# A change to a kernel

A Trainium2 kernel in raw Bass. Each change is traced through the code before it is run; then its result is given, and at the end why.

## The inputs

The reference program's inputs, by name, type and shape:

~~~text
x: float32 [16, 256, 256]
ctx_1024: float32 [16, 256, 256]
fside_BxSxS_0: float32 [16, 256, 256]
mask_Bx1x1xS2_ik0: int32 [16, 1, 1, 256]
mask_Bx16xSxS_bk1: bool [16, 16, 256, 256]
L0_attn_Wq: float32 [256, 256]
L0_attn_Wk: float32 [256, 256]
L0_attn_Wv: float32 [256, 256]
L0_attn_Wo: float32 [256, 256]
L0_xattn_Wq: float32 [256, 256]
L0_xattn_bq: float32 [256]
L0_xattn_Wk: float32 [256, 256]
L0_xattn_bk: float32 [256]
L0_xattn_Wv: float32 [256, 256]
L0_xattn_bv: float32 [256]
L0_xattn_Wo: float32 [256, 256]
L0_xattn_bo: float32 [256]
L0_ffn_w_router: float32 [256, 64]
L0_ffn_b_router: float32 [64]
L0_ffn_we_gate: float32 [64, 256, 128]
L0_ffn_we_up: float32 [64, 256, 128]
L0_ffn_we_down: float32 [64, 128, 256]
L0_ffn_ws_gate: float32 [256, 128]
L0_ffn_ws_up: float32 [256, 128]
L0_ffn_ws_down: float32 [128, 256]
L1_attn_Wq: float32 [256, 256]
L1_attn_bq: float32 [256]
L1_attn_Wk: float32 [256, 256]
L1_attn_bk: float32 [256]
L1_attn_Wv: float32 [256, 256]
L1_attn_bv: float32 [256]
L1_attn_Wo: float32 [256, 256]
L1_attn_bo: float32 [256]
L1_xattn_Wq: float32 [1024, 256]
L1_xattn_bq: float32 [1024]
L1_xattn_Wk: float32 [1024, 256]
L1_xattn_bk: float32 [1024]
L1_xattn_Wgk: float32 [1024, 256]
L1_xattn_bgk: float32 [1024]
L1_xattn_Wv: float32 [1024, 256]
L1_xattn_bv: float32 [1024]
L1_xattn_Wgv: float32 [1024, 256]
L1_xattn_bgv: float32 [1024]
L1_xattn_Wo: float32 [256, 1024]
L1_xattn_bo: float32 [256]
L1_ffn_gate_w: float32 [8, 256]
L1_ffn_w1: float32 [8, 1024, 256]
L1_ffn_w2: float32 [8, 256, 1024]
~~~

## The kernel

This version passes the check below. Parts that the changes do not touch are left out, as marked.

~~~python
from contextlib import ExitStack
import concourse.bass as bass
from concourse import mybir
F32 = mybir.dt.float32
BF16 = mybir.dt.bfloat16
F16 = mybir.dt.float16
F32R = mybir.dt.float32r
I32 = mybir.dt.int32
U32 = mybir.dt.uint32
U8 = mybir.dt.uint8
ACT = mybir.ActivationFunctionType
ALU = mybir.AluOpType
AX = mybir.AxisListType
P = 128
B, S, D = 16, 256, 256
H = 16
TT = S // P
DC = D // P
# ... lines 19 to 25 left out
PLAN_BLOCKS = {"L0_ffn": 160, "L1_ffn": 39}
# ... lines 27 to 46 left out
class KeyValues:
# ... lines 48 to 60 left out
    def sb(self, ctx, name, shape, dt=F32):
        return ctx.enter_context(self.nc.sbuf_tensor(f"{self.tag}_{name}", shape, dt))
    def sem(self, name):
        self.sems.append(self.nc.alloc_semaphore(name=f"{self.tag}_{name}"))
        return self.sems[-1]
# ... lines 66 to 114 left out
    def list_pool(self, pool, begun):
        def split_weight(i):
            pool.wait_ge(self.w_rounded, i + 1)
            pool.tensor_tensor(self.w_lo[i][:, :, :], self.stages[i], self.w_hi[i][:, :, :].bitcast(F32), ALU.subtract).then_inc(self.w_split, 1)
        def split_sources(j):
            pool.wait_ge(self.lx_rounded, j + 1)
            pool.tensor_tensor(self.lx_lo[j % 2][0][:, :, :], self.raws[j % 2][0], self.lx_hi[j % 2][0][:, :, :].bitcast(F32), ALU.subtract)
            pool.tensor_tensor(self.lx_lo[j % 2][1][:, :, :], self.raws[j % 2][1], self.lx_hi[j % 2][1][:, :, :].bitcast(F32), ALU.subtract).then_inc(self.lx_split, 1)
# ... lines 123 to 130 left out
    def list_scalar(self, act):
        act.sem_inc(self.lk_taken, self.RING)
        for r in range(self.RING):
            act.sem_inc(self.lk_kept[r], 16)
# ... lines 135 to 251 left out
    def scalar(self, act):
        act.sem_inc(self.k_taken, self.RING)
        for r in range(self.RING):
            act.sem_inc(self.k_kept[r], 16)
# ... lines 256 to 288 left out
    def begin_values(self, dve):
        dve.sem_inc(self.v_taken, self.RING)
        for r in range(self.RING):
            dve.sem_inc(self.v_kept[r], 16)
    def split_weight(self, dve, i):
        dve.wait_ge(self.w_rounded, i + 1)
        dve.tensor_tensor(self.w_lo[i][:, :, :], self.w[i - 2][:, :, :], self.w_hi[i][:, :, :].bitcast(F32), ALU.subtract).then_inc(self.w_split, 1)
    def split_sources(self, dve, i):
# ... lines 297 to 299 left out
        dve.tensor_tensor(self.x_lo[u][1][:, :, :], self.x[u][1][:, :, :], self.x_hi[u][1][:, :, :].bitcast(F32), ALU.subtract).then_inc(self.x_split, 1)
# ... lines 301 to 308 left out
def wide_attention_phase(nc, c, x_res, ident, ins, kv):
# ... lines 310 to 312 left out
    with ExitStack() as ctx:
        def sb(name, shape, dt=F32):
            return ctx.enter_context(nc.sbuf_tensor(f"{n_}_{name}", shape, dt))
        own_sems = []
        def sem(name):
            own_sems.append(nc.alloc_semaphore(name=f"{n_}_{name}"))
            return own_sems[-1]
        s_ps = [ctx.enter_context(nc.psum_tensor(f"{n_}_scores{i}", [P, 2, c.keys], F32)) for i in range(2)]
        t_ps = [ctx.enter_context(nc.psum_tensor(f"{n_}_turned{i}", [P, 512], F32)) for i in range(2)]
# ... lines 322 to 394 left out
        def exists(b):
            return not isinstance(b, int) or 0 <= b < B
# ... lines 397 to 410 left out
        with nc.Block() as block:
            @block.sync
            def _(sp):
# ... lines 414 to 425 left out
                def next_mask(b, s):
                    ahead, s_ahead = later(b, s, 2)
                    if exists(ahead):
                        sp.wait_ge(m_ready, ahead * NS + s_ahead + 1)
                        sp.sem_inc(mask_tick, 1)
# ... lines 431 to 440 left out
                def body(b, u):
                    for g in range(PAIRS):
                        next_mask(b, g * TT)
                        if exists(b + 1):
                            if not (isinstance(b, int) and b == -1 and g < KR):
                                sp.wait_ge(k_split, b * PAIRS + g + KR + 1)
                            if g == 0 and not (isinstance(b, int) and b == -1):
                                sp.wait_ge(a_ready[BANK[O7]], made(b, O7))
                                sp.sem_inc(values_tick, 1)
# ... lines 450 to 455 left out
            def _(pool):
                def rest_of_keys(b, g):
                    if exists(b):
                        pool.wait_ge(k_rounded, b * PAIRS + g + 1)
                        pool.tensor_tensor(kT[1][:, g % KR, :], k_raw[:, g % KR, :], kT[0][:, g % KR, :].bitcast(F32), ALU.subtract).then_inc(k_split, 1)
# ... lines 461 to 475 left out
                def body(b, u):
                    for s in range(NS):
                        if exists(b):
                            pool.wait_ge(r_ready, b * NS + s + 1)
                            pool.tensor_tensor(p[:, s % 4, :, :], p[:, s % 4, :, :], rsum[:, s % 2, :, None].to_broadcast([P, 2, c.keys]), ALU.mult).then_inc(n_ready, 1)
# ... lines 481 to 488 left out
            def _(dve):
                for k in range(2):
                    dve.sem_inc(a_free[k], 1)
# ... lines 492 to 519 left out
                def a_bank(b, use):
# ... lines 521 to 523 left out
                    dve.sem_inc(a_free[BANK[use]], 1)
# ... lines 525 to 535 left out
                def rest_of_rows(b):
# ... lines 537 to 539 left out
                    if rows is not None:
                        dve.tensor_tensor(zT[1][:, :, :], rows[:, :].rearrange("p (g q) -> p g q", q=S), zT[0][:, :, :].bitcast(F32), ALU.subtract).then_inc(a_free[BANK[Z]], 1)
                def rest_of_values(b, use, u):
# ... lines 543 to 545 left out
                    if rows is not None:
                        slot = y_slot(use, u)
                        dve.tensor_tensor(yT[1][:, slot, :], rows[:, 0:S], yT[0][:, slot, :].bitcast(F32), ALU.subtract).then_inc(a_free[BANK[use]], 1)
                def rest_of_query_weights():
                    dve.wait_ge(w_rounded, 1)
                    dve.scalar_tensor_tensor(wq[1][:, :, :], raw_wq, c.scale, wq[0][:, :, :].bitcast(F32), ALU.mult, ALU.subtract).then_inc(w_split, 1)
                def rest_of_output_weights():
                    dve.wait_ge(w_rounded, 2)
                    dve.tensor_tensor(wo[1][:, :, :], raw_wo, wo[0][:, :, :].bitcast(F32), ALU.subtract).then_inc(w_split, 1)
# ... lines 555 to 643 left out
            def _(pe):
# ... lines 645 to 673 left out
                def output_rows(step, u, t, first):
                    b = step + of(OUT)
                    if not exists(b):
                        if (t, first) == (0, 0):
                            pe.wait_ge(a_free[BANK[OUT]], emptied(step, OUT) - 1)
                            pe.sem_inc(a_ready[BANK[OUT]], 1)
# ... lines 680 to 693 left out
                def use_bank(step, use, u):
                    b = step + of(use)
                    k = BANK[use]
                    if not exists(b):
                        pe.wait_ge(a_free[k], emptied(step, use) - 1)
                        pe.sem_inc(a_ready[k], 1)
# ... lines 700 to 711 left out
                    if use == O0:
                        pe.wait_ge(v_in[u], b // 2 * 16 + 16 if isinstance(b, int) else (b - u) * 8 + 16)
# ... lines 714 to 745 left out
def narrow_attention_phase(nc, c, x_res, ident, ins, x_rest):
# ... lines 747 to 749 left out
    with ExitStack() as ctx:
        def sb(name, shape, dt=F32):
            return ctx.enter_context(nc.sbuf_tensor(f"{n}_{name}", shape, dt))
        own_sems = []
        def sem(name):
            own_sems.append(nc.alloc_semaphore(name=f"{n}_{name}"))
            return own_sems[-1]
        bank = [ctx.enter_context(nc.psum_tensor(f"{n}_bank{i}", [P, 512], F32)) for i in range(8)]
# ... lines 758 to 857 left out
        def exists(b):
            return not isinstance(b, int) or 0 <= b < B
# ... lines 860 to 872 left out
        def hold(eng, b, g):
            if exists(b) and c.held:
# ... lines 875 to 877 left out
                eng.sem_inc(hold_tick, 1)
                eng.affine_select(blocks, blocks, [[0, 2 * TT], [1, P]], ALU.is_ge, 0.0, base=0, channel_multiplier=-1).then_inc(p_held, 1)
        with nc.Block() as block:
# ... lines 881 to 895 left out
            def _(pool):
# ... lines 897 to 921 left out
                def key_bias(b):
                    if exists(b):
# ... lines 924 to 929 left out
                        pool.tensor_tensor(bkk[:, :, :], bk[:, None, :].to_broadcast([P, TT, D]), kept[:, :, None].to_broadcast([P, TT, D]), ALU.mult).then_inc(bkk_ready, 1)
                def split_weights():
                    for i, (key, w) in enumerate((("wq", wq), ("wk", wk), ("wv", wv), ("wo", wo))):
                        pool.wait_ge(w_rounded, i + 1)
                        pool.tensor_tensor(split[key][1][:, :, :], w[:, :, :], split[key][0][:, :, :].bitcast(F32), ALU.subtract).then_inc(w_split, 1)
                def split_source(b, u):
                    if exists(b):
                        pool.wait_ge(src_rounded, b + 1)
                        pool.tensor_tensor(src_of[u][1][:, :, :], srcT[u][:, :, :], src_of[u][0][:, :, :].bitcast(F32), ALU.subtract).then_inc(src_split, 1)
                def rope(b, raw, raw_ready, padded, padded_ready):
                    if exists(b):
# ... lines 941 to 946 left out
                        for t in range(TT):
                            for to, of in ((slice(0, half), slice(half, c.dk)), (slice(half, c.dk), slice(0, half))):
                                pool.tensor_tensor(s[:, t, :, to], r[:, t, :, of], sin[:, t, None, to].to_broadcast([P, H, half]), ALU.mult)
                            pool.tensor_tensor(m[:, t, :, :], r[:, t, :, :], cos[:, t, None, :].to_broadcast([P, H, c.dk]), ALU.mult)
# ... lines 951 to 976 left out
            def _(dve):
                for k in range(2):
                    dve.sem_inc(a_free[k], 1)
                dve.sem_inc(s_taken, FREE)
                dve.sem_inc(t_taken, FREE)
                def statistics(b):
                    if exists(b):
                        if x_rest and not (isinstance(b, int) and b < FIRST):
                            dve.wait_ge(x_rest, 16)
                        for t in range(TT):
                            dve.bn_stats(stats[:, t, :], x_res[:, bass.ds(b * TT + t, 1), :])
# ... lines 988 to 991 left out
                def normalise(b, u):
                    if exists(b):
                        dve.wait_ge(rstd_ready, b + 1)
                        for t in range(TT):
                            e = dve.tensor_scalar(z[u][:, t, :], x_res[:, bass.ds(b * TT + t, 1), :], mv[:, t, 0:1], rstd[:, t:t + 1], ALU.subtract, ALU.mult)
# ... lines 997 to 1000 left out
                if c.keymask:
                    dve.tensor_scalar(keep[:, :, :], mask_i[:, :, :], 0, None, ALU.not_equal)
                    dve.tensor_scalar(drop[:, :, :], mask_i[:, :, :], 0, MASKED / c.scale, ALU.is_equal, ALU.mult).then_inc(keep_ready, 1)
                dve.wait_ge(gp_set, 12 if c.keymask else 11)
                def maxima(b, g):
                    if exists(b):
                        for h in (2 * g, 2 * g + 1):
                            dve.wait_ge(s_full, b * H + h + 1)
                            scores = s_ps[SLOT[h]]
                            if c.causal:
                                dve.tensor_reduce(mp[:, 0, h, MAX:MAX + 1], scores[:, 0:P], AX.X, ALU.max, negate=True)
                                e = dve.tensor_reduce(mp[:, 1, h, MAX:MAX + 1], scores[:, P:3 * P], AX.X, ALU.max, negate=True)
                            else:
                                e = dve.tensor_reduce(mp[:, :, h, MAX], scores[:, :].rearrange("p (t k) -> p t k", k=S), AX.X, ALU.max, negate=True)
# ... lines 1015 to 1021 left out
                def a_bank(step, use):
# ... lines 1023 to 1025 left out
                    dve.sem_inc(a_free[use % 2], 1)
                def by_head(ap):
                    return ap.rearrange("p t (h d) -> p t h d", d=c.dk)
                def take_rows(step, use, bias, out, raw=None, raw_ready=None, padded_ready=None):
                    b = step + OF[use]
                    if raw is not None and exists(b) and not (isinstance(b, int) and b == 0):
# ... lines 1032 to 1044 left out
                def take_kept_keys(step):
# ... lines 1046 to 1052 left out
                    for t in range(TT):
                        e = dve.scalar_tensor_tensor(kp[:, t, :, 0:c.dk], by_head(rows)[:, t], kept[:, t:t + 1], by_head(bkk[:, :, :])[:, t], ALU.mult, ALU.add)
                    e.then_inc(a_free[K1 % 2], 1)
                def take_rest(step, use, pieces, rounded):
# ... lines 1057 to 1060 left out
                    if rows is not None:
                        dve.tensor_tensor(pieces[1][:, :, :], rows[:, :].rearrange("p (g q) -> p g q", q=S), pieces[0][:, :, :].bitcast(F32), ALU.subtract).then_inc(a_free[use % 2], 1)
                def divide(step):
# ... lines 1064 to 1070 left out
                    for t in range(TT):
                        dve.tensor_tensor(yn[:, t, :].rearrange("p (h d) -> p h d", d=c.dk), tiles[t][:, :, 0:c.dk],
                                          rsum[:, t, :, None].to_broadcast([P, H, c.dk]), ALU.mult).then_inc(a_free[(YT0, YT1)[t] % 2], 1)
# ... lines 1074 to 1110 left out
            def _(act):
# ... lines 1112 to 1116 left out
                def copy_out(step, use, dst):
# ... lines 1118 to 1120 left out
                    else:
                        act.sem_inc(a_free[use % 2], 1)
# ... lines 1123 to 1126 left out
                def round_source(b, u):
                    if exists(b):
                        act.wait_ge(src_in[u], src_count(b, u))
                        if not (isinstance(b, int) and b < 2):
# ... lines 1131 to 1156 left out
            def _(pe):
                def pair_of_heads(b, u, g):
# ... lines 1159 to 1175 left out
                    pe.sem_inc(tick, 1)
# ... lines 1177 to 1202 left out
                def use_bank(step, u, use):
                    b = step + OF[use]
                    k = use % 2
                    if not exists(b):
                        pe.wait_ge(a_free[k], emptied(step, use) - 1)
                        pe.sem_inc(a_ready[k], 1)
# ... lines 1209 to 1226 left out
                    if use == Q1 and isinstance(step, int) and step == -2:
                        pe.wait_ge(loaded, 16 * len(loads))
                        pe.wait_ge(gp_set, 12 if c.keymask else 11)
                    if use in (Q1, K1, V1):
                        pe.wait_ge(a_free[Z % 2], emptied(b - 2, Z))
                        if isinstance(b, int) and b == 0:
# ... lines 1233 to 1248 left out
                    if use == OUT:
                        if isinstance(b, int) and b == 0:
# ... lines 1251 to 1253 left out
                    if use in (Y0, Y1):
                        pe.sem_inc(tick, 1)
# ... lines 1256 to 1261 left out
                    elif use in (Q1, K1, V1, OUT):
# ... lines 1263 to 1271 left out
                    elif use in (Q2A, Q2B, K2A, K2B):
# ... lines 1273 to 1277 left out
                    elif use in (M0, M1):
# ... lines 1279 to 1282 left out
                    elif use in (Y0, Y1):
                        values = v[b % 2 if isinstance(b, int) else (u if use == Y0 else 1 - u)]
# ... lines 1285 to 1304 left out
def expert_phase(nc, layer, x_res, ident, ins, zs, ys, kv_task, out):
    moe0 = layer == "L0_ffn"
# ... lines 1307 to 1311 left out
    NF = F // P
    RB = S
    NB = PLAN_BLOCKS[layer]
    U = 5 if moe0 else 2
# ... lines 1316 to 1320 left out
    ROW = D if moe0 else D + E
    with ExitStack() as ctx:
        def sb(name, shape, dt=F32):
            return ctx.enter_context(nc.sbuf_tensor(f"{n}_{name}", shape, dt))
        own_sems = []
        def sem(name):
            own_sems.append(nc.alloc_semaphore(name=f"{n}_{name}"))
            return own_sems[-1]
        bank = [ctx.enter_context(nc.psum_tensor(f"{n}_bank{i}", [P, 512], F32)) for i in range(8)]
        t_ps, y_ps, h_ps = bank[0:2], bank[2:4], bank[4:8]
# ... lines 1331 to 1360 left out
        iota = rb("iota", [P, max(P, 2 * NB)], F16)
        token = rb("token", [P, TILES])
        filler = rb("filler", [P, 2 * NB])
# ... lines 1364 to 1422 left out
        with nc.Block() as block:
            @block.sync
            def _(sp):
                for dst, key in rloads:
                    sp.dma_start(dst[:], ins[key]).then_inc(loaded, 16)
                with sp.Fori(0, B // 2, 1) as pair:
                    for u in range(2):
                        sp.wait_ge(z_ready, pair * 2 + u + 1)
                        sp.dma_start(zs[:, 0:D].rearrange("(b t p) d -> b p t d", t=TT, p=P)[bass.ds(pair * 2 + u, 1)].rearrange("b p t d -> p (b t) d"), z[u][:, :, :]).then_inc(z_kept[u], 16)
# ... lines 1432 to 1436 left out
            def _(pool):
# ... lines 1438 to 1446 left out
                def shared_form(b):
                    pool.wait_ge(s_gated, b + 2)
                    pool.tensor_tensor(s_part[:, :], s_both[:, 0, :], s_sig[:, :], ALU.mult)
                    pool.drain()
                    pool.wait_ge(s_down, b + 1)
                    pool.tensor_tensor(s_hid[:, :], s_part[:, :], s_both[:, 1, :], ALU.mult).then_inc(s_formed, 1)
# ... lines 1453 to 1455 left out
                def weigh(b):
                    pool.wait_ge(chosen_ready, b + 1)
                    pool.tensor_tensor(gate[:, b * TT:(b + 1) * TT, :], chosen[b % 2][:, :, :], sc2[b % 2][:, :, :], ALU.mult).then_inc(sc_used, 1)
                def put(b):
                    pool.wait_ge(numbered, b + 1)
                    pool.tensor_tensor(place[:, b * TT:(b + 1) * TT, :], before_me[b % 2][:, :, :], chosen[b % 2][:, :, :], ALU.mult).then_inc(placed, 1)
# ... lines 1462 to 1473 left out
            def _(dve):
                dve.sem_inc(t_act, 1)
                dve.sem_inc(sc_used, 2)
                dve.sem_inc(placed, 2)
                if moe0:
                    for q in (s_gated, s_formed, s_down, s_taken, s_added):
                        dve.sem_inc(q, 1)
# ... lines 1481 to 1488 left out
                def normalise(seq):
# ... lines 1490 to 1493 left out
                    for t in range(TT):
                        e = dve.tensor_scalar(z[seq % 2][:, t, :], x_res[:, seq * TT + t, :], mv[:, t, 0:1], rstd[:, t:t + 1], ALU.subtract, ALU.mult)
# ... lines 1496 to 1507 left out
                def choose(b):
                    dve.wait_ge(sc_ready, b + 1)
                    if moe0:
# ... lines 1511 to 1522 left out
                        dve.tensor_tensor(msk[:, :, :].rearrange("p t (g e) -> p (t g) e", e=8), swb[:, :, :].rearrange("p t (g e) -> p (t g) e", e=8),
                                          left[:, :, :].rearrange("p t g -> p (t g)")[:, :, None].to_broadcast([P, TT * 8, 8]), ALU.mult)
# ... lines 1525 to 1554 left out
            def _(act):
# ... lines 1556 to 1567 left out
                def shared_take(b):
                    act.wait_ge(s_down, b + 2)
                    act.wait_ge(s_added, b + 1)
                    act.activation(s_y[:, :, :], y_ps[0][:, :].rearrange("p (t d) -> p t d", d=D), ACT.Copy).then_inc(s_taken, 1)
# ... lines 1572 to 1580 left out
            def _(pe):
# ... lines 1582 to 1602 left out
                def shared_down(b):
                    if moe0:
                        pe.wait_ge(s_formed, b + 2)
                        pe.wait_ge(s_taken, b + 1)
                        for t in range(TT):
                            e = pe.matmul(y_ps[0][:, t * D:(t + 1) * D], s_hid[:, t * P:(t + 1) * P], ws2[:, :], start=True, stop=True)
# ... lines 1609 to 1626 left out
        def sb(name, shape, dt=F32):
            return bctx.enter_context(nc.sbuf_tensor(f"{n}_{name}", shape, dt))
        NH, LISTED, RING = 2 * NB, TILES * K, 8
# ... lines 1630 to 1658 left out
        if moe0:
# ... lines 1660 to 1663 left out
            w2 = [w[:, DC * W1:].rearrange("p (f d) -> p f d", d=D) for w in w_all]
        else:
            w1 = [sb(f"w1_{i}", [P, DC, W1]) for i in range(U)]
            w2 = [sb(f"w2_{i}", [P, NF, D]) for i in range(U)]
        xin_flat = sb("xin", [P, U * TT * ROW])
        xin = [xin_flat[:, i * TT * ROW:(i + 1) * TT * ROW].rearrange("p (t d) -> p t d", d=ROW) for i in range(U)]
        PIECES = 1 if moe0 else 2
        TYPE = F32 if moe0 else F32R
        xT = [[sb(f"xT{i}_{p}", [P, DC, RB], TYPE) for p in range(PIECES)] for i in range(2)]
        hid = [[sb(f"hid{i}_{p}", [P, NF, RB], TYPE) for p in range(PIECES)] for i in range(2)]
        if not moe0:
            w1_of = [[sb(f"w1_{i}_{p}", [P, DC, W1], F32R) for p in range(2)] for i in range(2)]
            w2_of = [[sb(f"w2_{i}_{p}", [P, NF, D], F32R) for p in range(2)] for i in range(2)]
            w1_rounded = sem("w1_rounded")
            w2_rounded = sem("w2_rounded")
            w1_split = sem("w1_split")
# ... lines 1680 to 1686 stand in the diff
        if keys:
            by_chunk = "p (c n) -> p c n"
            keys.begin_list(bctx, bank[0:4], [xin_flat[:, 0:DC * keys.inner].rearrange(by_chunk, c=DC), w_flat[:, 0:DC * keys.inner].rearrange(by_chunk, c=DC)],
                            [[yo[0][:, :, :], yo[1][:, :, :]], [yo[2][:, :, :], yo[3][:, :, :]]])
        x_in = [sem(f"x_in{i}") for i in range(U)]
        w1_in = [sem(f"w1_in{i}") for i in range(WR if moe0 else U)]
        w2_in = [sem(f"w2_in{i}") for i in range(U)]
        y_out = [sem(f"y_out{i}") for i in range(U)]
# ... lines 1695 to 1701 left out
        TURNED0, XT0, H0, HID0, Y0, YO0 = U, 2, HP * U, HP * 2, U, 2
        GROUPS = (NB + G - 1) // G
# ... lines 1704 to 1706 left out
        def number_of(g, c):
            return g * G + c
        def round_of(g, c):
            return g * (G // U) + c // U
        def exists(g, c):
            return not isinstance(g, int) or 0 <= g * G + c < NB
        def owners(c):
            return 2 if moe0 and c % PART == PART - 1 else 1
        def row_block(g, c):
            if not moe0:
                return number_of(g, c)
# ... lines 1718 to 1723 left out
        def w_ring(c, h):
            return LOADS.index((c % G, h)) % WR if moe0 else c % U
# ... lines 1726 to 1728 left out
        def rows_of(rows, g, c):
            if isinstance(g, int):
                return rows[row_block(g, c) * RB:(row_block(g, c) + 1) * RB, :].rearrange("(p t) d -> p t d", t=TT)
            return rows.rearrange("(g p t) d -> g p t d", t=TT, p=P)[bass.ds(row_block(g, c), 1)].rearrange("g p t d -> p (g t) d")
        def expert(eng, g, c, h=0):
# ... lines 1734 to 1736 left out
            return eng.value_load(block_expert[0:1, bass.ds(at, 1)], min_val=0, max_val=E - 1)
# ... lines 1738 to 1746 left out
        with nc.Block() as block:
            @block.sync
            def _(sp):
                def load_w1(g, c):
                    if exists(g, c):
                        ex = expert(sp, g, c)
                        sp.wait_ge(w1_split, number_of(g, c) + 1)
                        sp.dma_start(w1[c % U][:, :, :], ins["w1"][bass.ds(ex, 1), :, :].rearrange("e p (c f) -> p (e c) f", c=DC)).then_inc(w1_in[c % U], 16)
                def load_w2(g, c):
                    if exists(g, c):
                        ex = expert(sp, g, c)
                        sp.wait_ge(w2_split, number_of(g, c) + 1)
                        sp.dma_start(w2[c % U][:, :, :], ins["w2"][bass.ds(ex, 1), :, :].rearrange("e p (f d) -> p (e f) d", d=D)).then_inc(w2_in[c % U], 16)
                def load_both(g, i):
                    c, h = LOADS[i]
                    ex = expert(sp, g, c, h)
                    if not (isinstance(g, int) and g == 0 and i < WR):
                        freed = i - WR
                        earlier = number_of(g + freed // len(LOADS), LOADS[freed][0])
                        sp.wait_ge(y_ready, Y0 + earlier + 1)
                    sp.dma_start(w_all[i % WR], ins["w"][bass.ds(ex, 1), :, :].rearrange("e p f -> p (e f)")).then_inc(w1_in[i % WR], 16)
                def load_first():
# ... lines 1769 to 1772 left out
                    else:
                        for c in range(U):
                            load_w1(0, c)
                            load_w2(0, c)
                        load_w1(0, U)
# ... lines 1778 to 1781 left out
                def body(g, c):
                    load_w1(g, c + U + 1)
                    load_w2(g, c + U)
# ... lines 1785 to 1791 left out
                    over_blocks(sp, body)
            @block.gpsimd
            def _(pool):
                def fetch(j):
                    if j < NB:
                        pool.wait_ge(turned, j + 1)
                        if not moe0:
                            pool.wait_ge(own_taken, j + 1)
# ... lines 1800 to 1809 stand in the diff
                        if j == 0:
                            pool.wait_ge(out_begun, 16)
                            pool.wait_ge(list_ready, 2)
                        else:
                            pool.wait_ge(y_out[(j - 1) % U], 32 * ((j - 1) // U + 1))
# ... lines 1815 to 1822 stand in the diff
                if not moe0:
                    pool.wait_ge(gates_kept, 16)
                for j in range(4):
                    fetch(j)
# ... lines 1827 to 1833 stand in the diff
            def _(pe):
                def turn(g, c):
                    if exists(g, c):
                        pe.wait_ge(x_in[c % U], round_of(g, c) * 32 + 32)
                        pe.wait_ge(xT_ready, number_of(g, c) + 1)
                        for cc in range(DC):
                            for t in range(TT):
                                e = pe.transpose(t_ps[c % 2][:, cc * S + t * P:cc * S + (t + 1) * P], xin[c % U][:, t, cc * P:(cc + 1) * P], ident[:, :])
# ... lines 1842 to 1848 left out
                def hidden(g, c):
                    if exists(g, c):
                        j = number_of(g, c)
# ... lines 1852 to 1862 left out
                                w = [w1[w_ring(c, h)]] if moe0 else w1_of[c % 2]
                                for u in range(2):
                                    for cc in range(DC):
                                        rows = slice((2 * q + u) * P, (2 * q + u + 1) * P)
                                        e = product(out[:, u * RB + h * wide:u * RB + (h + 1) * wide], [p[:, cc, rows] for p in w],
                                                    [p[:, cc, h * wide:(h + 1) * wide] for p in xT[c % 2]], cc == 0, cc == DC - 1)
                            e.then_inc(h_ready, 1)
                def down(g, c):
                    if exists(g, c):
                        j = number_of(g, c)
                        pe.wait_ge(hid_ready, HID0 + j * HP + HP)
                        if not moe0:
                            pe.wait_ge(w2_split, 2 + j + 1)
                        pe.wait_ge(yo_ready, j + 1)
                        for t in range(TT):
                            w = [w2[w_ring(c, t % owners(c))]] if moe0 else w2_of[c % 2]
                            for f in range(NF):
                                e = product(y_ps[c % 2][:, t * D:(t + 1) * D], [p[:, f, t * P:(t + 1) * P] for p in hid[c % 2]], [p[:, f, :] for p in w], f == 0, f == NF - 1)
                        e.then_inc(y_ready, 1)
                pe.wait_ge(owner_ready, 1)
                for i in range(2):
                    e = pe.matmul(h_ps[3][0:1, i * P:(i + 1) * P], owner[:, i:i + 1], ident[:, :], start=True, stop=True, skip_group_check=True)
                e.then_inc(owner_ps, 1)
# ... lines 1886 to 1902 left out
            def _(act):
                def copy_turned(g, c):
                    if exists(g, c):
                        j = number_of(g, c)
# ... lines 1907 to 1909 left out
                def activate(g, c):
                    if exists(g, c):
                        j = number_of(g, c)
# ... lines 1913 to 1921 left out
                def round_w1(g, c):
                    if exists(g, c) and not moe0:
                        j = number_of(g, c)
                        act.wait_ge(w1_in[c % U], round_of(g, c) * 16 + 16)
                        act.wait_ge(h_ready, j * HP + HP + H0 - 2 * HP)
                        act.activation(w1_of[c % 2][0][:, :, :], w1[c % U][:, :, :], ACT.Copy).then_inc(w1_rounded, 1)
                def round_w2(g, c):
                    if exists(g, c) and not moe0:
                        act.wait_ge(w2_in[c % U], round_of(g, c) * 16 + 16)
                        act.wait_ge(y_ready, Y0 - 2 + number_of(g, c) + 1)
                        act.activation(w2_of[c % 2][0][:, :, :], w2[c % U][:, :, :], ACT.Copy).then_inc(w2_rounded, 1)
# ... lines 1933 to 1946 left out
                def store(g, c):
                    if exists(g, c) and moe0:
                        act.wait_ge(yo_ready, YO0 + number_of(g, c) + 1)
                        act.dma_start(rows_of(ys, g, c), yo[c % U][:, :, :]).then_inc(y_out[c % U], 16)
# ... lines 1951 to 1956 left out
                over_blocks(act, body)
                if moe0:
                    for i in range(U):
                        act.wait_ge(y_out[i], 16 * ((NB - i + U - 1) // U))
            @block.vector
            def _(dve):
                for q, k in ((turned, TURNED0), (xT_ready, XT0), (h_ready, H0), (hid_ready, HID0), (y_ready, Y0), (yo_ready, YO0)):
                    dve.sem_inc(q, k)
                if not moe0:
                    dve.sem_inc(w1_split, 2)
                    dve.sem_inc(w2_split, 2)
                    dve.sem_inc(own_taken, 2)
                if not moe0:
                    dve.tensor_reduce(gmax[:, :], gate[:, :, :], AX.X, ALU.max)
                    dve.drain()
                    dve.tensor_tensor(gate[:, :, :], gate[:, :, :], gmax[:, :, None].to_broadcast([P, TILES, E]), ALU.subtract).then_inc(centred, 1)
                dve.tensor_scalar(counted[:, 0, :], base[:, :], float(RB // 2 - 2 if moe0 else RB - 2), None, ALU.add)
                dve.tensor_scalar(counted[:, 1, :], base[:, :], float(RB - 2), None, ALU.add)
                dve.drain()
                dve.tensor_scalar(counted[:, :, :], counted[:, :, :], 8, None, ALU.logical_shift_right)
                dve.drain()
                dve.tensor_copy(blocks[:, :, :], counted[:, :, :])
                dve.drain()
                if moe0:
                    dve.tensor_tensor(blocks[:, 1, :], blocks[:, 1, :], blocks[:, 0, :], ALU.subtract)
# ... lines 1982 to 1989 left out
                dve.tensor_tensor(first_row[:, :], ends[:, 0, :], blocks[:, 0, :], ALU.subtract)
# ... lines 1991 to 1994 left out
                dve.tensor_scalar(first_row[:, :], first_row[:, :], float(RB), None, ALU.mult)
                dve.tensor_reduce(owner[:, 0:KINDS + 1], begun[:, 0:KINDS + 1, :], AX.X, ALU.add)
# ... lines 1997 to 2001 left out
                if moe0:
                    dve.tensor_scalar(paired[:, :], blocks[:, 0, :], float(RB), None, ALU.mult)
                    dve.tensor_scalar(jump[:, :], ends[:, 1, :], float(-P), float(NB * RB), ALU.mult, ALU.add)
                    dve.drain()
                    dve.tensor_tensor(jump[:, :], jump[:, :], paired[:, :], ALU.subtract)
                    dve.tensor_tensor(spot[:, :, :], place[:, :, :], paired[:, None, :].to_broadcast([P, TILES, E]), ALU.is_gt)
                    dve.drain()
                    dve.tensor_tensor(jump[:, :], jump[:, :], first_row[:, :], ALU.subtract)
                    dve.drain()
                    dve.tensor_tensor(spot[:, :, :], spot[:, :, :], jump[:, None, :].to_broadcast([P, TILES, E]), ALU.mult)
# ... lines 2012 to 2018 left out
                dve.scalar_tensor_tensor(place[:, :, :], place[:, :, :], 0.0, spot[:, :, :], ALU.is_gt, ALU.mult)
# ... lines 2020 to 2033 left out
                if not moe0:
                    dve.wait_ge(e_done, 1)
                    dve.scalar_tensor_tensor(gate[:, :, :], place[:, :, :], 0.0, gate[:, :, :], ALU.is_gt, ALU.mult)
                    dve.drain()
                    dve.tensor_reduce(gsum[:, :], gate[:, :, :], AX.X, ALU.add)
# ... lines 2039 to 2041 left out
                    dve.tensor_tensor(gate[:, :, :], gate[:, :, :], gsum[:, :, None].to_broadcast([P, TILES, E]), ALU.mult).then_inc(gates_ready, 1)
                for i, (tile, k) in enumerate(picks):
# ... lines 2044 to 2049 left out
                    dve.tensor_scalar(hot_high[:, i % RING, :], iota[:, 0:NH], high_f[:, tile, k:k + 1], token[:, tile:tile + 1], ALU.is_equal, ALU.mult).then_inc(high_made, 1)
# ... lines 2051 to 2053 left out
                dve.scalar_tensor_tensor(shift[:, :], summed[:, :], 0.0, summed[:, :], ALU.is_gt, ALU.subtract)
                dve.scalar_tensor_tensor(empty[:, :], summed[:, :], 0.0, filler[:, :], ALU.is_equal, ALU.mult)
                dve.drain()
                dve.scalar_tensor_tensor(listed[:, :], empty[:, :], float(MIDDLE), shift[:, :], ALU.add, ALU.subtract).then_inc(list_ready, 1)
# ... lines 2058 to 2065 left out
                else:
                    dve.tensor_scalar(away[:, :], summed[:, :], 0.0, float(2 * B * S), ALU.is_equal, ALU.mult)
                    dve.drain()
                    dve.scalar_tensor_tensor(dest[:, :], away[:, :], float(MIDDLE), shift[:, :], ALU.add, ALU.subtract).then_inc(list_ready, 1)
                def shares(tile, part):
                    to = slice(tile, tile + 1) if isinstance(tile, int) else bass.ds(tile, 1)
# ... lines 2072 to 2074 left out
                    elif part == 1:
                        dve.tensor_tensor(matched[:, :, :], match[:, :, :], gate[:, to, :].to_broadcast(shape), ALU.mult)
                    elif part == 2:
                        dve.tensor_reduce(share[:, to, :].rearrange("p a k -> p (a k)"), matched[:, :, :], AX.X, ALU.add)
                def form(g, c):
                    if exists(g, c):
                        j = number_of(g, c)
                        dve.wait_ge(sg_ready, j + 1)
                        dve.wait_ge(y_ready, Y0 - 2 + j + 1)
                        dve.tensor_tensor(hid[c % 2][0][:, 0, :], sg[c % 2][:, :], h_ps[c % 2][:, RB:2 * RB], ALU.mult).then_inc(hid_ready, 1)
                def take(g, c):
                    if not exists(g, c):
                        return
                    j = number_of(g, c)
                    dve.wait_ge(y_ready, Y0 + j + 1)
                    if not (isinstance(g, int) and g == 0 and c < U):
# ... lines 2091 to 2097 stand in the diff
                def take_gates(g, c):
# ... lines 2099 to 2109 stand in the diff
                        dve.tensor_tensor(xT[c % 2][1][:, :, :], t_ps[c % 2][:, :].rearrange("p (c q) -> p c q", q=S), xT[c % 2][0][:, :, :].bitcast(F32), ALU.subtract).then_inc(xT_ready, 1)
                def split_hidden(g, c):
                    if exists(g, c):
                        for q in range(HP):
                            dve.wait_ge(hid_rounded, number_of(g, c) * HP + q + 1)
                            dve.scalar_tensor_tensor(hid[c % 2][1][:, 2 * q:2 * q + 2, :], h_ps[q][:, :].rearrange("p (u r) -> p u r", u=2), 0.0,
                                                     hid[c % 2][0][:, 2 * q:2 * q + 2, :].bitcast(F32), ALU.max, ALU.subtract).then_inc(hid_ready, 1)
                if moe0:
# ... lines 2118 to 2127 left out
                def body(g, c):
                    if moe0:
                        form(g, c + 1)
                    else:
                        split_turned(g, c + 2)
                        split_hidden(g, c + 1)
                        split_w1(g, c + 3)
# ... lines 2135 to 2140 stand in the diff
                    body(g, c)
                    if moe0:
                        if c % PART < 3:
                            shares(g * PARTS + c // PART, c % PART)
                        dve.drain()
                assert not moe0 or GROUPS * PARTS == TILES
                over_blocks(dve, step)
        bctx.close()
        rctx.close()
        if moe0:
# ... lines 2151 to 2162 left out
            with nc.Block() as block:
# ... lines 2164 to 2176 left out
                def _(pool):
                    for i, (tile, k) in enumerate(order):
                        if i >= NG:
                            pool.wait_ge(b_used, i - NG + 1)
                        pool.indirect_dma_start(back[:, i % NG, :], None, ys, bass.IndirectOffsetOnAxis(ap=slots[:, tile, k:k + 1], axis=0)).then_inc(b_in[i % NG], 16)
                @block.vector
                def _(dve):
                    if keys:
                        keys.begin_values(dve)
                    dve.tensor_reduce(weight[:, :], share[:, :, :], AX.X, ALU.add)
# ... lines 2187 to 2191 left out
                    dve.scalar_tensor_tensor(share[:, :, :], share[:, :, :], 2.5, weight[:, :, None].to_broadcast([P, TILES, K]), ALU.mult, ALU.mult)
                    dve.drain()
                    for i, (tile, k) in enumerate(order):
# ... lines 2195 to 2204 left out
                        dve.scalar_tensor_tensor(x_res[:, tile, :], back[:, i % NG, :], share[:, tile, k:k + 1], x_res[:, tile, :], ALU.mult, ALU.add).then_inc(b_used, 1)
# ... lines 2206 to 2339 left out
~~~

## The check

Each version is built for the chip and then run in the instruction-level simulator with its race detector on. The run must end, and the outputs must be finite and agree with the reference within bounds. A version can fail by a data race, a semaphore race, a deadlock, NaN or inf, wrong values, a read of memory that it has not written, or a refusal by the build. The simulator fills memory that was never written with NaN and refuses most reads of bytes that still belong to an earlier tile. The race detector takes semaphore waits and drains, with what follows from them, as order. Queue order serves between TensorE's matmuls and transposes, except in the row-tile case below; on another engine it does not order a compute instruction's write after an earlier compute instruction's read, whatever the distance. It also counts as data races, when nothing orders them, two engines on one PSUM bank and 32-partition quadrant, reads included; two matmuls from different row tiles of one tiling mode into one bank and quadrant; and two Pool instructions in which different Q7 cores both read or both write the same 16 partitions, the cores being counted from each operand's start partition. A wait on an engine's compute instruction covers its earlier compute instructions. Most reads of SBUF or PSUM bytes last written under another tensor's name are refused, padding included.

## Change 1, to the kernel above

~~~diff
--- before.py
+++ after.py
@@ -1680,7 +1680,7 @@
             w2_split = sem("w2_split")
             xT_rounded = sem("xT_rounded")
             hid_rounded = sem("hid_rounded")
-            own = [sb(f"own{i}", [P, TT, 1]) for i in range(2)]
+            own = [sb(f"own{i}", [P, TT]) for i in range(2)]
             own_taken = sem("own_taken")
         sg = [sb(f"sg{i}", [P, RB]) for i in range(2)] if moe0 else None
         yo = [sb(f"yo{i}", [P, TT, D]) for i in range(U)]
@@ -1800,10 +1800,10 @@
                         at = row_block(j // G, j % G)
                         for t in range(TT):
                             pool.indirect_dma_start(xin[j % U][:, t, :], None, zs, bass.IndirectOffsetOnAxis(ap=listed[:, 2 * at + t:2 * at + t + 1], axis=0)).then_inc(x_in[j % U], 16)
-                def split_w2(j):
-                    if j < NB and not moe0:
+                def split_first_w2(j):
+                    if not moe0:
                         pool.wait_ge(w2_rounded, j + 1)
-                        pool.tensor_tensor(w2_of[j % 2][1][:, :, :], w2[j % U][:, :, :], w2_of[j % 2][0][:, :, :].bitcast(F32), ALU.subtract).then_inc(w2_split, 1)
+                        pool.tensor_tensor(w2_of[j][1][:, :, :], w2[j][:, :, :], w2_of[j][0][:, :, :].bitcast(F32), ALU.subtract).then_inc(w2_split, 1)
                 def add_rows(j):
                     if not moe0:
                         pool.wait_ge(yo_ready, YO0 + j + 1)
@@ -1815,8 +1815,8 @@
                         for t in range(TT):
                             pool.indirect_dma_start(out_rows, bass.IndirectOffsetOnAxis(ap=dest[:, 2 * j + t:2 * j + t + 1], axis=0), yo[j % U][:, t, :], None,
                                                     bounds_check=B * S - 1, oob_is_err=False, compute_op=ALU.add).then_inc(y_out[j % U], 16)
-                split_w2(0)
-                split_w2(1)
+                split_first_w2(0)
+                split_first_w2(1)
                 if keys:
                     keys.list_pool(pool, owner_taken)
                 pool.wait_ge(list_ready, 1)
@@ -1827,7 +1827,6 @@
                 for j in range(NB):
                     fetch(j + 4)
                     add_rows(j)
-                    split_w2(j + 2)
                 if not moe0:
                     pool.wait_ge(y_out[(NB - 1) % U], 32 * ((NB - 1) // U + 1))
             @block.tensor
@@ -2091,7 +2090,7 @@
                         dve.wait_ge(y_out[c % U], round_of(g, c) * (16 if moe0 else 32))
                     if not moe0:
                         for t in range(TT):
-                            e = dve.tensor_scalar(yo[c % U][:, t, :], y_ps[c % 2][:, t * D:(t + 1) * D], own[c % 2][:, t, :], None, ALU.mult)
+                            e = dve.tensor_scalar(yo[c % U][:, t, :], y_ps[c % 2][:, t * D:(t + 1) * D], own[c % 2][:, t:t + 1], None, ALU.mult)
                         e.then_inc(yo_ready, 1)
                         return
                     dve.tensor_copy(yo[c % U][:, :, :], y_ps[c % 2][:, :].rearrange("p (t d) -> p t d", d=D)).then_inc(yo_ready, 1)
@@ -2099,11 +2098,15 @@
                     if exists(g, c):
                         ex = expert(dve, g, c)
                         dve.drain()
-                        dve.tensor_copy(own[c % 2][:, :, :], xin[c % U][:, :, bass.ds(ex + D, 1)]).then_inc(own_taken, 1)
+                        dve.tensor_reduce(own[c % 2][:, :], xin[c % U][:, :, bass.ds(ex + D, 1)], AX.X, ALU.max).then_inc(own_taken, 1)
                 def split_w1(g, c):
                     if exists(g, c):
                         dve.wait_ge(w1_rounded, number_of(g, c) + 1)
                         dve.tensor_tensor(w1_of[c % 2][1][:, :, :], w1[c % U][:, :, :], w1_of[c % 2][0][:, :, :].bitcast(F32), ALU.subtract).then_inc(w1_split, 1)
+                def split_w2(g, c):
+                    if exists(g, c):
+                        dve.wait_ge(w2_rounded, number_of(g, c) + 1)
+                        dve.tensor_tensor(w2_of[c % 2][1][:, :, :], w2[c % U][:, :, :], w2_of[c % 2][0][:, :, :].bitcast(F32), ALU.subtract).then_inc(w2_split, 1)
                 def split_turned(g, c):
                     if exists(g, c):
                         dve.wait_ge(xT_rounded, number_of(g, c) + 1)
@@ -2135,6 +2138,7 @@
                     take(g, c)
                     if not moe0:
                         take_gates(g, c + 2)
+                        split_w2(g, c + 2)
                 if keys:
                     dve.wait_ge(keys.lx_split, keys.QUADS)
                 def step(g, c):
~~~

### Trace

1. The hunks, in order.
 - Hunk 1: `own` goes from two tiles `[P, TT, 1]` to two tiles `[P, TT]`, 8 bytes per partition either way.
 - Hunk 2: Pool's `split_w2(j)` becomes `split_first_w2(j)`, with tile index j in place of `j % 2` and `j % U`. It waits on `w2_rounded` and increments `w2_split`.
 - Hunk 3: Pool calls it for 0 and 1 only.
 - Hunk 4: Pool's loop loses `split_w2(j + 2)`.
 - Hunk 5: `take` reads the scalar `own[c % 2][:, t:t + 1]`.
 - Hunk 6: `take_gates` fills `own` with a `tensor_reduce` max in place of a copy, and a new DVE `split_w2(g, c)` is defined.
 - Hunk 7: the DVE body ends with `split_w2(g, c + 2)` when not moe0.

2. `own`. The reduce reads `xin[c % U][:, :, bass.ds(ex + D, 1)]`, shape [128, 2, 1], and reduces the last axis to [128, 2], which is the shape of `own[c % 2][:, :]`. A maximum over one element is that element. The operands are fp32 in SBUF, and a free-axis reduce is legal on VectorE. The scalar in `take` is [128, 1], as a pointer scalar must be, and both columns are written by the reduce.

3. Is `own` ordered on DVE? In body 0, `take(0)` reads `own[0]`, then `take_gates(2)` runs `dve.drain()` before it writes `own[0]`. The next reader of `own[0]` is `take(2)`, and `take_gates(3)` in body 1 drains between. The drain closes both directions. `own_taken` still rises by 1 per block, so `fetch`'s `own_taken >= j + 1` against the initial 2 keeps its count.

4. Indices of `split_first_w2`. For j = 0 and 1 with U = 2, j, `j % 2` and `j % U` agree. The waits are `w2_rounded >= 1` and `>= 2`. NB is 39, so dropping `j < NB` changes nothing.

5. Counts of `w2_split`. DVE begins with `sem_inc(w2_split, 2)`. Pool adds split 0 (3) and split 1 (4). DVE adds split 2 (5) in body 0, split 3 (6) in body 1, and split 38 (41) in body 36. The consumers are `down(j)`, which waits for `2 + j + 1`, and `load_w2(j)`, which waits for `j + 1`. `down(38)` needs 41, so the totals agree. Blocks 39, 40 and 41 fall to `exists` on the static tail.

6. Does DVE's new wait make a cycle? In body 0, `split_w2(0, 2)` waits for `w2_rounded >= 3`. `round_w2(2)` needs `w2_in[0] >= 32` and `y_ready >= Y0 + 1`. The load of block 2 needs `w2_split >= 3`, given by Pool's split 0. `y_ready >= Y0 + 1` is `down(0)`, which `take(0)` has already waited for. In body 20, split 22 needs load 22 (`w2_split >= 23`, which is split 20, done in body 18) and `down(20)`, again already taken. No printed line makes these wait on work behind `split_w2`. The place of `round_w2` in the ACT body is left out, so the ACT side rests on unseen lines.

7. Data of DVE's split. It writes `w2_of[0][1]` for block 2, last read by `down(0)`. `take(0)` waits for `y_ready >= Y0 + 1`, so that read is over. It reads `w2[0]` after `w2_rounded >= 3`, which covers the load and ACT's rounding. The inputs are fp32 or its bitcast, and all operands are [128, NF, D], from partition 0, so no quadrant mismatch arises. Successive DVE writes of one `w2_of` slot have the drain of `take_gates` between them.

8. `w2_split` now has two incrementing engines once the loop runs. Can DVE's increment for block 2 come before Pool's for block 1? In the old code every split increment came from Pool, in order, so `>= 4` meant split 1. Now 4 can be made of 2 + Pool's split 0 + DVE's split 2, unless split 1 is ordered before split 2.

9. What orders DVE's split 2? It needs `w2_rounded >= 3`. That needs `down(0)`, which waits for `w2_split >= 3`: split 0 only. It also needs `load_w2(2)`, which waits for `w2_split >= 3` too: split 0 again. `w2_rounded >= 2`, which starts split 1, shows that split 1 may begin, not that it is done. None of these semaphore waits names split 1's completion.

10. Is there a path through Pool's later work? After split 1 Pool waits for `list_ready` and `gates_kept` and issues the gathers of `fetch`. Block 2's `x_in` reaches DVE through `turn(2)`, `xT_rounded` and `split_turned(0, 2)`, which precedes `split_w2(0, 2)`. So DVE follows a DMA issued behind split 1. A DMA's completion semaphore reports that its data landed. The Trainium skill's GPSIMD engine page says an instruction's completion gates only what waits on its semaphore, and that consecutive Pool instructions are not a barrier between Q7 cores. Its DMA page has a pair of Q7 cores build the descriptors, and does not say that the other cores are by then done with split 1. Queue place alone does not show completion. No `pool.drain()` and no wait on `w2_split` stands between split 1 and the gathers in the printed lines.

11. Could the rule that a wait on an engine's compute instruction covers its earlier compute instructions carry over? It would if the gather counted as a Pool instruction whose completion follows split 1. The semaphore of an indirect DMA is raised by DMA engines, so the rule does not plainly apply. `add_rows(0)` also issues only DMAs, and DVE first waits for `y_out[0]` in body 2, after splits 2 and 3. This is the one point on which the version could still pass.

12. Consequences. `down(1)` waits for `w2_split >= 4` and reads `w2_of[1][1]`, Pool's split 1 output. `load_w2(3)` waits for the same value and overwrites `w2[1]`, split 1's input. Both can be released by split 2 while split 1 runs. The ambiguous wait is the cause, and a data race on these tiles would be its effect. In usual timing split 1 ends long before, so values would be right and only the detector would object.

13. Weighing. The shapes, the counts, the new reduce and DVE's own data order close, and no deadlock shows. The fault that stays open is `w2_split`, incremented by Pool and by DVE with only split 0 proven before split 2. The forecast is a semaphore race at the wait for 4, with a pass possible if the Pool-issued gathers count as ordered behind split 1.

Verdict before the run: it fails with a semaphore race (chance of passing: 40 in 100).

### Result

The version failed with a semaphore race.

~~~text
SemaphoreRace: DVE (I-29986) increments semaphore 153:L1_ffn_w2_split from 4 to 5 and is not ordered after SP (I-30628)'s wait for it >= 4, which can be met by Pool (I-27510) (incremented it to 4) and also by this update: on hardware the wait may pass after either.
~~~

## Trying a fix

Steps 8 and 9 found it: SP's `>= 4` is `load_w2` for block 3, Pool's increment to 4 is split 1, DVE's 4 to 5 is split 2. A wait in DVE's `split_w2` lets DVE see split 1 complete before incrementing.

~~~diff
--- before.py
+++ after.py
@@ -2107,4 +2107,5 @@
                     if exists(g, c):
                         dve.wait_ge(w2_rounded, number_of(g, c) + 1)
+                        dve.wait_ge(w2_split, number_of(g, c) + 2)
                         dve.tensor_tensor(w2_of[c % 2][1][:, :, :], w2[c % U][:, :, :], w2_of[c % 2][0][:, :, :].bitcast(F32), ALU.subtract).then_inc(w2_split, 1)
                 def split_turned(g, c):
~~~

For block 2 the wait asks for 4, which is 2 plus both Pool splits, so DVE's increment follows the ones SP counted. For block j it asks for j + 2, already owed by DVE's previous split. Pool's splits precede the gathers that `take(0)` depends on, so no cycle shows. The remaining risk is a second fault, in unseen lines or from Pool's lost pacing, hidden by the first. Chance of passing: 88 in 100.

The patched version passed the check.

The pass confirms that ordering DVE's increment after split 1 is enough for `load_w2` and `down`; the patched version was not run on a chip. The patch cures the fault and keeps the whole change. It gives up only the chance of DVE's split of block 2 overlapping Pool's split 1. From block 3 on, the new wait asks only for DVE's own previous split.

## Why change 1 failed

The message names SP's wait and the two increments that can meet it. The rule behind it is that a wait for at least a count races with an increment that can also meet it in place of one it counted, and that is ordered neither after the wait nor after the increments it counted. Before the change Pool made every split's increment in block order, so 4 meant split 1.

The message says hardware may pass after either. An early 4 would let the load overwrite `w2[1]` during split 1, but whether a chip's timing reaches that is not run.

The trace in hindsight. Steps 8 and 9 decided it, and they hold: two incrementing engines, with split 0 alone proven before split 2.

The doubt of step 11 is settled for this check. The patched version orders DVE's increment after split 1, not after SP's wait, and passes. So order after the counted increments suffices, and the path through Pool's gathers did not supply it. Step 6 rested on the unseen place of `round_w2` in ACT's body, and step 10 on the unseen place of `turn` in PE's. Step 12's claim that split 1 ends long before in usual timing is a guess. Its possible data race has the same cause and goes with the same wait.

To carry over. When some of a loop's increments move to another engine while the first trips stay, check for each wait value near the handover whether the new engine's first increment is ordered after the old engine's last, or else after every wait that counts an old increment which the new one is not ordered after.
